# A change to a kernel

A Trainium2 kernel in Tile for eight cores. Each change is traced through the code before it is run; then its result is given, and at the end why.

## The inputs

From the reference program:

~~~python
kernel_name = 'mk_early_fusion_d1_tok_img1024_r4_c85035'
~~~

The reference program's inputs, by name, type and shape, before any split over the cores:

~~~text
x: bfloat16 [8, 3, 96, 96]
txt: bfloat16 [8, 128, 256]
L0_tok_w: bfloat16 [256, 768]
L0_tok_b: bfloat16 [256]
L0_tok_cls_token: bfloat16 [256]
L0_tok_pos: bfloat16 [37, 256]
L0_attn_W_qkv: bfloat16 [768, 256]
L0_attn_W_o: bfloat16 [256, 256]
L0_ffn_router_w: bfloat16 [256, 8]
L0_ffn_router_b: bfloat16 [8]
L0_ffn_w1: bfloat16 [8, 256, 2048]
L0_ffn_b1: bfloat16 [8, 2048]
L0_ffn_w2: bfloat16 [8, 1024, 256]
L0_ffn_b2: bfloat16 [8, 256]
~~~

## The kernel

This version passes the check below. Parts that the changes do not touch are left out, as marked.

~~~python
import ml_dtypes
import numpy as np
import concourse.bass as bass
from concourse import mybir
from concourse.kernels.custom_comms.operand import get_peer_info
from concourse.libnrt import PhysicalAddress, logical_to_physical_core_id
F32 = mybir.dt.float32
BF = mybir.dt.bfloat16
F16 = mybir.dt.float16
I32 = mybir.dt.int32
U32 = mybir.dt.uint32
ALU = mybir.AluOpType
ACTF = mybir.ActivationFunctionType
AX = mybir.AxisListType
GROUPS = [list(range(8))]
NA = 37
NB = 128
NT = 165
CAP = 48
NS = 8 * CAP
KT3 = CAP // 16
HEAD = 32
NM = 2 * HEAD + 4
ROUNDS = -(-NT // CAP)
EPS = 1e-5
def input_shard_spec():
    ax = ("core_a", "core_b", "hbm")
    return {
        "x": (ax, None, None, None),
        "txt": (ax, None, None),
        "L0_ffn_w1": (ax, None, None),
        "L0_ffn_b1": (ax, None),
        "L0_ffn_w2": (ax, None, None),
        "L0_ffn_b2": (ax, None),
    }
def _constants():
    ident = np.eye(128, dtype=np.float32)
    r = np.arange(128)
    swap = np.zeros((128, 128), np.float32)
    swap[r ^ 1, r] = 1.0
    perm = np.zeros((128, 36), np.float32)
    for c in range(3):
        for h in range(6):
            for k in range(2):
                perm[c * 12 + h * 2 + k, c * 12 + k * 6 + h] = 1.0
    sel = np.zeros((128, 128), np.float32)
    sel[np.arange(NA), np.arange(NA)] = 1.0
    sel[37, 0] = 1.0
    sel[38, 1:NA] = 1.0
    before = (r[:, None] < r[None, :]).astype(np.float32)
    fold = ((r[:, None] // 32 == r[None, :] // 32) & (r[:, None] % 16 == r[None, :] % 16)).astype(np.float32)
    mask1 = (r[:, None] <= r[None, :]).astype(np.float32)
    mask2 = np.zeros((128, NA), np.float32)
    mask2[:NA] = np.arange(NA)[:, None] <= np.arange(NA)[None, :]
    row = np.zeros((128, 64), np.float32)
    row[0, 16:24] = row[0, 24:32] = CAP * np.arange(8)
    expect = np.broadcast_to(np.array([16.0, 16.0, 0.0, NT], np.float32), (128, 4))
    ident = np.concatenate([ident, perm], axis=1)
    ci = np.concatenate([swap, sel], axis=1).astype(ml_dtypes.bfloat16)
    cb = np.concatenate([fold, mask1, mask2, row, expect, before], axis=1).astype(ml_dtypes.bfloat16)
    inv = 10000.0 ** (np.arange(0, 16, 2, dtype=np.float64) / 16)
    ang = np.arange(NT, dtype=np.float64)[None, :] / inv[:, None]
    cs = np.zeros((128, NT), np.float64)
    for p in range(128):
        q = p % 32
        if q < 16:
            cs[p] = np.cos(ang[q // 2])
        else:
            cs[p] = np.sin(ang[(q - 16) // 2]) * (-1.0 if q % 2 == 0 else 1.0)
    return ci, cb, cs.astype(np.float32), ident
def to_first(tc, cc, moves):
    for arm in tc.SwitchCoreId([mybir.EngineType.Pool], n=128):
        rank = arm.logical % 8
        pas = [
            PhysicalAddress.from_phys(
                logical_to_physical_core_id(arm.logical - rank + q, arm.node_id_4), node_id=arm.pa.node_id
            )
            for q in range(8)
        ]
        peer = get_peer_info(pas[rank], pas[0])
        for dst, src, sem in moves:
            cc.remote_dma(
                dst[:, rank, :],
                src,
                remote_sem=sem,
                pid=peer.peer_pid,
                routing_id=peer.peer_routing_id,
                dma_engine_mask=peer.peer_dma_mask,
            )
        if rank == 0:
            for dst, src, sem in moves:
                cc.wait_inc(sem, sum(get_peer_info(q, pas[0]).peer_dma_mask.bit_count() for q in pas), acquire=[dst])
def kernel(tc, ins, outs):
    nc = tc.nc
    out = outs[0]
    ci_np, cb_np, cf_np, id_np = _constants()
    ci_d = nc.inline_tensor(ci_np, name="consti")
    cb_d = nc.inline_tensor(cb_np, name="constb")
    cf_d = nc.inline_tensor(cf_np, name="constf")
    id_d = nc.inline_tensor(id_np, name="constd")
    ib_d = nc.inline_tensor(id_np.astype(ml_dtypes.bfloat16), name="conste")
    V, S, G, T = nc.vector, nc.scalar, nc.gpsimd, nc.tensor
    with tc.sbuf_pool(name="sb", bufs=1) as sb, tc.sbuf_pool(name="wk", bufs=2) as wk, tc.psum_pool(
        name="keep", bufs=1
    ) as keep:
        h2p = keep.tile([128, 2, 256], F32, name="h2p")
        lgp = keep.tile([128, 512], F32, name="lgp")
        rx = sb.tile([128, 10, NM], BF, name="rx")
        rx2 = sb.tile([128, 257], BF, name="rx2")
        rxf = sb.tile([128, 8, 2 * CAP], BF, name="rxf")
        yr = sb.tile([128, KT3, 256], BF, name="yr")
        gB = sb.tile([128, 8, 256], BF, name="gB")
        gA = sb.tile([NA, 8, 256], BF, name="gA")
        ci = sb.tile([128, ci_np.shape[1]], BF, name="ci")
        idb = sb.tile([128, 164], BF, name="idb")
        cb = sb.tile([128, cb_np.shape[1]], BF, name="cb")
        cs = sb.tile([128, NT], F32, name="cs")
        pat = sb.tile([36, 8, 96], BF, name="pat")
        patP = sb.tile([36, 6, 8, 16], BF, name="patP")
        hx = sb.tile([128, 2, 256], BF, name="hx")
        wtok = sb.tile([128, 2, 768], BF, name="wtok")
        wqkv = sb.tile([128, 6, 256], BF, name="wqkv")
        wo = sb.tile([128, 2, 256], BF, name="wo")
        pcb = sb.tile([39, 256], BF, name="pcb")
        rw = sb.tile([128, 2, 8], BF, name="rw")
        rb = sb.tile([128, 8], BF, name="rb")
        w1 = sb.tile([128, 2, 2048], BF, name="w1")
        w2 = sb.tile([128, 8, 256], BF, name="w2")
        b1n = sb.tile([16, 128], BF, name="b1n")
        b2r = sb.tile([1, 256], BF, name="b2r")
        txt = hx[:, 0, :]
        tw, wq = ins["L0_tok_w"], ins["L0_attn_W_qkv"]
        def load_qkv(eng, a):
            eng.dma_start(
                out=wqkv[:, 2 * a : 2 * a + 2], in_=wq[256 * a : 256 * a + 256, :].rearrange("(c p) i -> p c i", p=128)
            )
        nc.sync.dma_start(out=wtok[:, 0, :], in_=tw[0:128, :])
        nc.scalar.dma_start(out=idb[:], in_=ib_d[:, :])
        nc.sync.dma_start(out=pat[:], in_=ins["x"][0].rearrange("c (a y) w -> (c a) y w", y=8))
        nc.scalar.dma_start(out=wtok[:, 1, :], in_=tw[128:256, :])
        nc.sync.dma_start(out=ci[:], in_=ci_d[:, :])
        load_qkv(nc.sync, 1)
        nc.sync.dma_start(out=txt, in_=ins["txt"][0, :, :])
        load_qkv(nc.sync, 0)
        load_qkv(nc.sync, 2)
        nc.sync.dma_start(out=cs[:], in_=cf_d[:, :])
        nc.sync.dma_start(out=cb[:], in_=cb_d[:, :])
        nc.sync.dma_start(out=wo[:], in_=ins["L0_attn_W_o"][:, :].rearrange("(c p) i -> p c i", p=128))
        nc.sync.dma_start(out=rw[:], in_=ins["L0_ffn_router_w"][:, :].rearrange("(c p) e -> p c e", p=128))
        nc.sync.dma_start(out=rb[:], in_=ins["L0_ffn_router_b"][:].unsqueeze(0).broadcast_to([128, 8]))
        nc.sync.dma_start(out=b1n[:], in_=ins["L0_ffn_b1"][0, :].rearrange("(c p) -> c p", p=128))
        nc.sync.dma_start(out=b2r[:], in_=ins["L0_ffn_b2"][:, :])
        nc.sync.dma_start(out=w1[:], in_=ins["L0_ffn_w1"][0, :, :].rearrange("(c p) f -> p c f", p=128))
        nc.sync.dma_start(out=w2[:], in_=ins["L0_ffn_w2"][0, :, :].rearrange("(c p) d -> p c d", p=128))
        nc.gpsimd.dma_start(out=pcb[0:NA, :], in_=ins["L0_tok_pos"][:, :])
        nc.gpsimd.dma_start(out=pcb[37:38, :], in_=ins["L0_tok_cls_token"][:].unsqueeze(0))
        nc.gpsimd.dma_start(out=pcb[38:39, :], in_=ins["L0_tok_b"][:].unsqueeze(0))
        ident = idb[:, 0:128]
        perm = idb[0:36, 128:164]
        swap = ci[:, 0:128]
        sel = ci[0:39, 128:256]
        fold = cb[:, 0:128]
        mask1 = cb[:, 128:256]
        mask2 = cb[:, 256 : 256 + NA]
        o_ = 256 + NA
        initrow = cb[0:1, o_ : o_ + 64]
        expect = cb[:, o_ + 64 : o_ + 68]
        before = cb[:, o_ + 68 : o_ + 196]
        S.preload_act_table_set("natural_log_exp_and_others")
        dz = sb.tile([128, 512], BF, name="dz")
        V.memset(dz[:], 0.0)
        epst = sb.tile([128, 1], F32, name="epst")
        V.memset(epst[:], EPS)
        patT = sb.tile([128, 6, 128], BF, name="patT")
        V.memset(patT[:], 0.0)
        ones = sb.tile([128, 128], BF, name="ones")
        V.memset(ones[:], 1.0)
        v12 = sb.tile([128, 2, 16, 17], BF, name="v12")
        V.memset(v12[:, :, :, 16], 1.0)
        v1, v2 = v12[:, 0], v12[:, 1]
        bad = sb.tile([128, 4], F32, name="bad")
        hall = sb.tile([128, 2, 256], F32, name="hall")
        fin = sb.tile([128, 2, 256], BF, name="fin")
        xnT = sb.tile([128, 2, 256], BF, name="xnT")
        G.memset(xnT[:, :, NT:], 0.0)
        qT = sb.tile([128, 4, NT], BF, name="qT")
        kT = sb.tile([128, 4, 256], BF, name="kT")
        G.memset(kT[:, :, NT:], 0.0)
        pt1 = sb.tile([128, 4, 4, NT], BF, name="pt1")
        pt2 = sb.tile([128, 4, 4, 128], BF, name="pt2")
        G.memset(pt2[:, :, :, 0:91], 0.0)
        iota = sb.tile([128, KT3, 8, 16], F16, name="iota")
        G.iota(
            iota[:],
            pattern=[[16, KT3], [CAP, 8], [1, 16]],
            base=0,
            channel_multiplier=0,
            allow_small_or_imprecise_dtypes=True,
        )
        iotm = sb.tile([128, 32], F16, name="iotm")
        G.iota(
            iotm[:], pattern=[[1, 32]], base=-1024, channel_multiplier=0, allow_small_or_imprecise_dtypes=True
        )
        first32 = sb.tile([1, 128], BF, name="first32")
        G.memset(first32[:], 0.0)
        G.memset(first32[:, 0:32], 1.0)
        b2z = sb.tile([1, 260], BF, name="b2z")
        G.memset(b2z[:], 0.0)
        xn2 = sb.tile([128, 2, 257], BF, name="xn2")
        G.memset(xn2[:], 1.0)
        def rstd_of(var_ap, n, name):
            e = wk.tile([128, n], F32, name=name + "e")
            S.activation(e[:], var_ap, ACTF.Ln, bias=epst[:])
            r = wk.tile([128, n], F32, name=name + "r")
            S.activation(r[:], e[:], ACTF.Exp, scale=-0.5)
            return r
        wkT = sb.tile([128, 2, 2, 16, 32], BF, name="wkT")
        wvT = sb.tile([128, 2, 256], BF, name="wvT")
        woT = sb.tile([128, 2, 256], BF, name="woT")
        wtT = sb.tile([128, 6, 256], BF, name="wtT")
        worh = sb.tile([128, 2, 8], BF, name="worh")
        rwc = sb.tile([128, 2, 8], F32, name="rwc")
        rwh = sb.tile([128, 2, 2, 8], BF, name="rwh")
        b1T = sb.tile([128, 16], F32, name="b1T")
        hlo = sb.tile([128, 256], BF, name="hlo")
        sums = sb.tile([128, 2, 2, 8], F32, name="sums")
        on = sb.tile([128, 2, 2, 8, 16], BF, name="on")
        oT = sb.tile([128, 2, 2, 128], BF, name="oT")
        hT = sb.tile([128, 3, 2, 128], BF, name="hT")
        h2s = sb.tile([128, 128], F32, name="h2s")
        def warm(tile2d, n, cols):
            for _ in range(n):
                T.matmul(tile2d[:, 0:cols], lhsT=dz[:, 0:128], rhs=dz[:, 0:cols], start=True, stop=True)
        main = tc.manual_schedule(
# ... lines 235 to 237 left out
        with tc.psum_pool(name="pa", bufs=6, reuse_waits="tile") as ps:
            def mm(shape, name, dt=F32):
                return ps.tile(shape, dt, name=name, tag="mm")
            warm(h2p[:].rearrange("p a b -> p (a b)"), 5, 512)
            V.tensor_copy(patP[:].rearrange("p w y x -> p y w x"), pat[:].rearrange("p y (w x) -> p y w x", x=16))
            def tok_weights(dd):
                tiles = []
                for kk in range(2):
                    p = mm([128, 3, 128], "wtp", BF)
                    for k in range(3):
                        f = (3 * kk + k) * 128
                        T.transpose(p[:, k, :], wtok[:, dd, f : f + 128], ident)
                    tiles.append(p)
                return tiles
            def tok_evac(dd, kk, tiles, copy):
                copy(
                    wtT[:, 3 * kk : 3 * kk + 3, dd * 128 : (dd + 1) * 128], tiles[kk][:]
                )
# ... lines 256 to 279 left out
            def stats(src, sfx):
                st = wk.tile([128, 6], F32, name="st1" + sfx)
                mv = wk.tile([128, 2], F32, name="mv1" + sfx)
                V.bn_stats(st[:], src)
                V.bn_aggr(mv[:], st[:])
                return mv, rstd_of(mv[:, 1:2], 1, "ln1" + sfx)
            def normal(src, mv, r):
                xn = wk.tile([128, 256], BF, name="xn")
                V.tensor_scalar(xn[:], src, mv[:, 0:1], r[:, 0:1], op0=ALU.subtract, op1=ALU.mult)
                return xn
            def turn(xn):
                p = mm([128, 2, 128], "xnp", BF)
                for c in range(2):
                    T.transpose(p[:, c, :], xn[:, c * 128 : (c + 1) * 128], ident)
                return p
            def qk_weights(qk, ii):
                p = mm([128, 4, 4, 32], "wqkp", BF)
                for oc in range(2):
                    src = wqkv[:, qk * 2 + oc, ii * 128 : (ii + 1) * 128]
                    to = p[:, :, 2 * oc : 2 * oc + 2, :].rearrange("p j i d -> p i j d")
                    T.transpose(to[:, :, :, 0:16], src, ident)
                    T.transpose(to[:, :, :, 16:32], src, swap)
                return lambda copy: copy(wkT[:, ii, qk], p[:].rearrange("p j i d -> p (j i) d"))
            def square_weights(w, dst, copy):
                p = mm([128, 2, 256], "wvop", BF)
                for ii in range(2):
                    for oc in range(2):
                        T.transpose(p[:, ii, oc * 128 : (oc + 1) * 128], w[:, oc, ii * 128 : (ii + 1) * 128], ident)
                copy(dst[:], p[:])
# ... lines 309 to 321 left out
            square_weights(wqkv[:, 4:6, :], wvT, S.copy)
            csb = cs[:].unsqueeze(1).broadcast_to([128, 2, NT])
            def qk_mm(qk, jj):
                p = mm([128, 2, NT], "qkp")
                for j in range(2):
                    for ii in range(2):
                        T.matmul(
                            p[:, j, :],
                            lhsT=wkT[:, ii, qk, 4 * (2 * jj + j) : 4 * (2 * jj + j) + 4, :],
                            rhs=xnT[:, ii, 0:NT],
                            start=(ii == 0),
                            stop=(ii == 1),
                        )
                return p
            def k_mul(p):
                kk = wk.tile([128, 2, NT], BF, name="kk")
                V.tensor_mul(kk[:], p[:], csb)
                return kk
            def k_fold(kk, jj):
                p = mm([128, 2, NT], "kfp")
                T.matmul(p[:], lhsT=fold, rhs=kk[:], start=True, stop=True)
                S.copy(kT[:, 2 * jj : 2 * jj + 2, 0:NT], p[:])
            def values():
                p = mm([128, 2, 16, 16], "vp")
                for t in range(2):
                    for ii in range(2):
                        T.matmul(
                            p[:, t],
                            lhsT=xnT[:, ii, 128 * t : 128 * t + 128],
                            rhs=wvT[:, ii, :],
                            start=(ii == 0),
                            stop=(ii == 1),
                        )
                return p
# ... lines 356 to 368 left out
        with tc.psum_pool(name="pb", bufs=2, reuse_waits="tile") as ps:
            def scores(g):
                rows = slice(32 * g, 32 * g + 32)
                p = ps.tile([128, 2, 512], F32, name="sp")
# ... lines 373 to 390 left out
            def masks(j):
                n = 4 if j < 3 else 2
                for a in range(0, 4, n):
                    V.tensor_mul(
                        pt1[:, j, a : a + n, 0:128],
                        pt1[:, j, a : a + n, 0:128],
                        mask1.unsqueeze(1).broadcast_to([128, n, 128]),
                    )
                V.tensor_mul(pt2[:, j, :, 91:], pt2[:, j, :, 91:], mask2.unsqueeze(1).broadcast_to([128, 4, NA]))
            def mix(j, o):
                for i in range(4):
                    h = 4 * j + i
                    b, a = o[:, 0, h % 8, :], o[:, 1, h % 8, :]
                    T.matmul(a, lhsT=pt1[:, j, i, 0:128], rhs=v1[:, h, :], start=True, stop=True)
                    T.matmul(b, lhsT=pt1[:, j, i, NA:NT], rhs=v1[:, h, :], start=True, stop=False)
                    T.matmul(b, lhsT=pt2[:, j, i, :], rhs=v2[:, h, :], start=False, stop=True)
            def inverse(o):
                r = wk.tile([128, 2, 8], F32, name="rec")
                V.reciprocal(r[:], o[:, :, :, 16])
                return r
            def keep_sums(half, o):
                S.copy(sums[:, half], o[:, :, :, 16])
            def normalise(half, o, r):
                V.tensor_mul(on[:, :, half], o[:, :, :, 0:16], r[:].unsqueeze(3).broadcast_to([128, 2, 8, 16]))
            def out_turn(half, copy):
                p = ps.tile([128, 2, 128], BF, name="oTp", tag="sp")
                for t in range(2):
                    T.transpose(p[:, t, :], on[:, t, half].rearrange("p h d -> p (h d)"), ident)
                copy(oT[:, half], p[:])
            def project(half):
                for t in range(2):
                    T.matmul(
                        h2p[:, t, :],
                        lhsT=oT[:, half, t, :],
                        rhs=woT[:, half, :],
                        start=False,
                        stop=(half == 1),
                        skip_group_check=True,
                    )
            def route_o(half):
                for t in range(2):
                    T.matmul(
                        lgp[:, t * 8 : t * 8 + 8],
                        lhsT=oT[:, half, t, :],
                        rhs=worh[:, half, :],
                        start=False,
                        stop=(half == 1),
                        skip_group_check=True,
                    )
            def fill(n):
                for _ in range(n):
                    T.matmul(
                        h2p[:, 0, :], lhsT=dz[:, 0:128], rhs=dz[:, 0:256], start=False, stop=False, skip_group_check=True
                    )
            hTp = ps.tile([128, 3, 2, 128], BF, name="hTp", tag="o")
            o0 = ps.tile([128, 2, 8, 17], F32, name="o0", tag="o")
            scores(0)
            scores(1)
            T.matmul(lgp[:, 0:64], lhsT=ones[0:1, :], rhs=initrow, start=True, stop=False, skip_group_check=True)
            rwp = lgp[:, 40:48]
            for c in range(2):
                T.matmul(rwp, lhsT=ones[:], rhs=rw[:, c, :], start=False, stop=(c == 1), skip_group_check=True)
            rwm = wk.tile([128, 8], F32, name="rwms")
            V.tensor_scalar(rwm[:], rwp, 1.0 / 256, None, op0=ALU.mult)
            G.tensor_tensor(rwc[:], rw[:], rwm[:].unsqueeze(1).broadcast_to([128, 2, 8]), ALU.subtract)
            G.tensor_copy(rwh[:, :, 0, :], rwc[:])
            G.tensor_tensor(rwh[:, :, 1, :], rwc[:], rwh[:, :, 0, :], ALU.subtract)
            G.tensor_copy(hall[:, 0, :], txt)
            G.tensor_copy(b2z[:, 0:256], b2r[:])
            place = sb.tile([128, 128], BF, name="place")
            G.tensor_scalar(place[:], ident, -1024.0, None, op0=ALU.mult)
            G.tensor_tensor(place[:], place[:], before, ALU.add)
            G.memset(gB[:], 0.0)
            G.memset(gA[:], 0.0)
# ... lines 465 to 478 left out
            o1 = ps.tile([128, 2, 8, 17], F32, name="o1", tag="o")
            wop = ps.tile([128, 2, 256], BF, name="wop", tag="sp")
# ... lines 481 to 491 left out
            for oc in range(2):
                for hl in range(2):
                    for c in range(2):
                        T.matmul(
                            lgp[:, 48 + 8 * c : 56 + 8 * c],
                            lhsT=wo[:, oc, c * 128 : (c + 1) * 128],
                            rhs=rwh[:, oc, hl, :],
# ... lines 499 to 502 left out
            fill(3)
            S.copy(worh[:], lgp[:, 48:64].rearrange("p (c e) -> p c e", c=2))
            normalise(1, o1, inverse(o1))
            out_turn(1, V.tensor_copy)
# ... lines 507 to 512 left out
            for t, s, hl in ((0, 0, 0), (0, 0, 1), (1, 1, 0), (1, 1, 1), (1, 2, 0)):
                for c in range(2):
                    T.matmul(
                        lgp[:, t * 8 : t * 8 + 8],
                        lhsT=hT[:, s, c, :],
                        rhs=rwh[:, c, hl, :],
# ... lines 519 to 522 left out
        with tc.collective(
            replica_groups=GROUPS, shared_outs=[rx[:], rx2[:], yr[:], gB[:], gA[:]], sems=9
        ) as cc, tc.psum_pool(name="pc", bufs=4, reuse_waits="tile") as ps:
            st = wk.tile([128, 2, 6], F32, name="st2")
            mv = sb.tile([128, 2, 2], F32, name="mv2")
            lg = sb.tile([128, 2, 8], F32, name="lg")
            oh = sb.tile([128, 2, 8], BF, name="oh")
            dst = wk.tile([128, 2], F32, name="dst")
            pm = sb.tile([128, 2, KT3, 8, 16], BF, name="pm")
            tx = sb.tile([128, 8, NM], BF, name="tx")
            tx2 = sb.tile([128, 257], BF, name="tx2")
            def dummies(n, cols=256):
                p = ps.tile([128, 512], F32, name="dump", tag="ga")
                warm(p, n, cols)
            ys = [ps.tile([128, 256], F32, name="y%d" % k, bufs=1) for k in range(2)]
            p = ps.tile([128, 16], BF, name="b1p", tag="ga")
            T.transpose(p[:], b1n[:], ident[0:16, 0:16])
            S.copy(b1T[:], p[:])
            for y in ys:
                T.matmul(y[:], lhsT=ones[0:1, :], rhs=b2r[:], start=True, stop=False, skip_group_check=True)
            dummies(14)
            for t in range(2):
                V.bn_stats(st[:, t, :], h2p[:, t, :])
            for t in range(2):
                V.bn_aggr(mv[:, t, :], st[:, t, :])
            r = rstd_of(mv[:, :, 1], 2, "ln2")
            for half in range(2):
                sm = sums[:, half].rearrange("p a b -> p (a b)")
                gz = wk.tile([128, 16], F32, name="gz")
                gz2 = wk.tile([128, 16], F32, name="gz2")
                V.tensor_scalar(gz[:], sm, 1e-20, None, op0=ALU.is_ge)
                V.scalar_tensor_tensor(
                    gz2[:], sm, 1e30, gz[:], op0=ALU.is_le, op1=ALU.mult, accum_out=bad[:, half : half + 1]
                )
            for t in range(2):
                V.scalar_tensor_tensor(
                    lg[:, t, :], lgp[:, 8 * t : 8 * t + 8], r[:, t : t + 1], rb[:], op0=ALU.mult, op1=ALU.add
                )
            nmr = wk.tile([128, 2], F32, name="nmr")
            V.scalar_tensor_tensor(nmr[:], mv[:, :, 0], -1.0, r[:], op0=ALU.mult, op1=ALU.mult)
            for t in range(2):
                S.activation(xn2[:, t, 0:256], h2p[:, t, :], ACTF.Identity, bias=nmr[:, t : t + 1], scale=r[:, t : t + 1])
            mx = wk.tile([128, 2], F32, name="mx")
            V.reduce_max(mx[:], lg[:], axis=AX.X)
            V.tensor_tensor(oh[:], lg[:], mx[:].unsqueeze(2).broadcast_to([128, 2, 8]), ALU.is_ge)
            for o_, l_, r_ in (
                (lgp[:, 16:24], before, oh[:, 0, :]),
                (lgp[:, 24:32], ones[:], oh[:, 0, :]),
                (lgp[:, 24:32], before[0:NA], oh[0:NA, 1, :]),
            ):
                T.matmul(o_, lhsT=l_, rhs=r_, start=False, stop=True, skip_group_check=True)
            for t in range(2):
                u = wk.tile([128, 8], F32, name="u8")
                V.scalar_tensor_tensor(
                    u[:], lgp[:, 16 + 8 * t : 24 + 8 * t], 0.0, oh[:, t, :], op0=ALU.add, op1=ALU.mult,
                    accum_out=dst[:, t : t + 1],
                )
            for t in range(2):
                V.tensor_scalar(pm[:, t], iota[:], dst[:, t : t + 1], None, op0=ALU.is_equal)
            dummies(2, 320)
            T.matmul(lgp[:, 32:40], lhsT=ones[:], rhs=oh[:, 0, :], start=False, stop=True, skip_group_check=True)
            T.matmul(lgp[:, 32:40], lhsT=ones[0:NA, :], rhs=oh[0:NA, 1, :], start=False, stop=True, skip_group_check=True)
            ov = wk.tile([128, 8], F32, name="ov")
            ov2 = wk.tile([128, 8], F32, name="ov2")
            V.tensor_scalar(ov[:], lgp[:, 32:40], float(CAP), 0.0, op0=ALU.is_gt, op1=ALU.add, accum_out=bad[:, 2:3])
            V.tensor_scalar(ov2[:], lgp[:, 32:40], 1.0, 0.0, op0=ALU.mult, op1=ALU.add, accum_out=bad[:, 3:4])
            V.tensor_copy(tx[:, :, 2 * HEAD :], bad[:].unsqueeze(1).broadcast_to([128, 8, 4]))
            xd = [ps.tile([128, 8, HEAD], F32, name="xdp%d" % c, tag="ga") for c in range(2)]
            for t, n in ((0, NB), (1, NA)):
                for c in range(2):
                    T.matmul(
                        xd[c][:],
                        lhsT=xn2[0:n, t, c * 128 : (c + 1) * 128],
                        rhs=pm[0:n, t, 0:2].rearrange("p k e s -> p e k s"),
                        start=(t == 0),
                        stop=(t == 1),
                    )
            x2p = ps.tile([128, 257], F32, name="x2p", tag="ga")
            for t, n in ((0, NB), (1, NA)):
                T.matmul(x2p[:], lhsT=pm[0:n, t, 2].rearrange("p e s -> p (e s)"), rhs=xn2[0:n, t, :], start=(t == 0), stop=(t == 1))
            for c in range(2):
                (S.copy if c == 1 else V.tensor_copy)(tx[:, :, c * HEAD : (c + 1) * HEAD], xd[c][:])
            V.tensor_copy(tx2[:], x2p[:])
            dum = wk.tile([1, 1], F32, name="dum")
            S.activation(dum[:], xn2[0:1, 1, 0:1], ACTF.Sigmoid)
            inc = cc.remote_dma_broadcast_einops(rx[:, 0:8, :], tx[:], remote_sem=cc.sems[0], rearrange="R P S F -> S P R F")
            inc2 = cc.remote_dma_broadcast_einops(rx2[:], tx2[:], remote_sem=cc.sems[6], rearrange="R (S p) f -> S (R p) f")
            cc.wait_inc(cc.sems[0], inc, acquire=[rx[:, 0:8, :]])
            cc.wait_inc(cc.sems[6], inc2, acquire=[rx2[:]])
            ne = wk.tile([128, 33], F32, name="ne")
            fl = wk.tile([128, 1], BF, name="fl")
            fi = sb.tile([1, 1], I32, name="fi")
            ysend = sb.tile([128, KT3, 256], BF, name="ysend")
            yo = lgp[:, 192:448]
            def up(f, k):
                e = 8 if k else 10
                n = 16 * e
                pp = ps.tile([128, 2, n], F32, name="ag", tag="ga")
                for ag in (1, 0):
                    for c in range(2):
                        T.matmul(
                            pp[:, ag],
                            lhsT=w1[:, c, ag * 1024 + f * 128 : ag * 1024 + (f + 1) * 128],
                            rhs=rx[:, 0:e, c * HEAD + 16 * k : c * HEAD + 16 * k + 16],
                            start=(c == 0),
                            stop=(c == 1),
                        )
                return pp
            def gate(f, k, pp):
                sg = wk.tile([128, 128 if k else 160], BF, name="sgx%d" % k, bufs=3)
                S.activation(sg[:], pp[:, 1], ACTF.Sigmoid, bias=b1T[:, 8 + f : 9 + f])
                ac = wk.tile([128, 128 if k else 160], BF, name="ac%d" % k, bufs=7 if k else 8)
                V.scalar_tensor_tensor(ac[:], pp[:, 0], b1T[:, f : f + 1], sg[:], op0=ALU.add, op1=ALU.mult)
                if k == 0:
                    wide.append(ac)
                ready.append(((f, k), ac))
            def down(f, k, ac):
                T.matmul(ys[k][:], lhsT=ac[:, 0:128], rhs=w2[:, f, :], start=False, stop=(f == 7), skip_group_check=True)
            wide, ready = [], []
            def down_rest(f0):
                for f in range(f0, f0 + 4):
                    g = slice(32 * (f - f0), 32 * (f - f0) + 32)
                    T.matmul(
                        yo[g],
                        lhsT=wide[f][:, 128:160],
                        rhs=w2[:, f, :],
                        start=False,
                        stop=(f0 == 4),
                        skip_group_check=True,
                    )
            S.copy(h2s[:], h2p[:, 0, 0:128])
            T.matmul(lgp[:, 192:452], lhsT=first32[:], rhs=b2z[:], start=True, stop=False, skip_group_check=True)
            pmT = sb.tile([128, KT3, 2, 128], BF, name="pmT")
            for i, k in enumerate((0, 2, 1)):
                p = ps.tile([128, 2, 128], BF, name="pmTp", tag="ga")
                for t in range(2):
                    T.transpose(p[:, t, :], pm[:, t, k].rearrange("p e s -> p (e s)"), ident)
                V.tensor_copy(pmT[:, i], p[:])
            dummies(5)
            posn = wk.tile([128, 1], F32, name="posn")
            pk = sb.tile([128, 32], BF, name="pk")
            pk4 = sb.tile([128, 4, 32], BF, name="pk4")
            pks = wk.tile([128, 1], F32, name="pks")
            pkT = sb.tile([128, 128], BF, name="pkT")
            def pack_place():
                T.matmul(lgp[:, 500:501], lhsT=place[:], rhs=rx2[:, 256:257], start=False, stop=True, skip_group_check=True)
                V.tensor_copy(posn[:], lgp[:, 500:501])
                V.tensor_scalar(pk[:], iotm[:], posn[:], 0.0, op0=ALU.is_equal, op1=ALU.add, accum_out=pks[:])
            def pack():
                for c in range(2):
                    T.matmul(
                        lgp[:, 128 + 32 * c : 160 + 32 * c],
                        lhsT=rx2[:, c * 128 : (c + 1) * 128],
                        rhs=pk[:],
                        start=False,
                        stop=True,
                        skip_group_check=True,
                    )
                S.copy(
                    rx[:, 8:10, 0 : 2 * HEAD].rearrange("p b (c k s) -> p c b k s", c=2, k=2)[:, :, :, 0, :],
                    lgp[:, 128:192].rearrange("p (c b s) -> p c b s", c=2, b=2),
                )
            def pack_turn():
                T.matmul(
                    lgp[:, 0:128], lhsT=pk4[:].rearrange("p a b -> p (a b)"), rhs=ident, start=False, stop=True,
                    skip_group_check=True,
                )
                V.tensor_copy(pkT[:], lgp[:, 0:128])
            order = [(f, 1) for f in range(4)] + [(f, 0) for f in range(8)] + [(f, 1) for f in range(4, 8)]
            def combine(i):
                T.matmul(cB[:], lhsT=pmT[:, i, 0, :], rhs=yr[:, i, 0:128], start=(i == 0), stop=(i == 2))
                for t, c0 in ((0, 128), (1, 0)):
                    T.matmul(
                        h2p[:, t, c0:],
                        lhsT=pmT[:, i, t, :],
                        rhs=yr[:, i, c0:],
                        start=False,
                        stop=(i == 2),
                        skip_group_check=True,
                    )
            ysc = wk.tile([128, 256], BF, name="ysc")
            yop = []
            def unpack_turn():
                yop.append(ps.tile([128, 256], F32, name="yop", tag="ga"))
                T.matmul(yop[0][:], lhsT=pkT[:], rhs=ysc[:], start=True, stop=True)
            def give_back(i, sem):
                inc = cc.remote_dma_broadcast_einops(
                    yr[:, i, :], ysend[:, i, :], remote_sem=cc.sems[sem], rearrange="R (S p) f -> S (R p) f"
                )
                cc.wait_inc(cc.sems[sem], inc, acquire=[yr[:, i, :]])
            def finish_one():
                (f, k), ac = ready.pop(0)
                if (f, k) == (3, 0):
                    down_rest(0)
                down(f, k, ac)
                if (f, k) == (7, 0):
                    V.tensor_copy(ysend[:, 0, :], ys[0][:])
            b0 = up(*order[0])
            pack_place()
            b1 = up(*order[1])
            gate(*order[0], b0)
            b2 = up(*order[2])
            b3 = up(*order[3])
            gate(*order[1], b1)
            gate(*order[2], b2)
            pack()
            gate(*order[3], b3)
            finish_one()
            finish_one()
            V.tensor_copy(pk4[:], pk[:].unsqueeze(1).broadcast_to([128, 4, 32]))
            for n, step in list(enumerate(order))[4:]:
                gate(*step, up(*step))
                if n < 13 and len(ready) > 4:
                    finish_one()
                if n == 7:
                    pack_turn()
                if n == 5:
                    V.tensor_tensor(
                        ne[:, 0:32].rearrange("p (a b) -> p a b", b=4),
                        rx[:, 0:8, 2 * HEAD :],
                        expect.unsqueeze(1).broadcast_to([128, 8, 4]),
                        ALU.not_equal,
                    )
                    V.scalar_tensor_tensor(
                        ne[:, 32:33], rx2[:, 256:257], 1.0, pks[:], op0=ALU.mult, op1=ALU.not_equal
                    )
                if n == 6:
                    V.reduce_max(fl[:], ne[:], axis=AX.X)
                if n == 9:
                    T.matmul(
                        lgp[:, 448:449], lhsT=ones[:], rhs=fl[:], start=False, stop=True, skip_group_check=True
                    )
                if n == 9:
                    V.tensor_scalar(fi[:], lgp[0:1, 448:449], 0.0, None, op0=ALU.is_gt)
            down_rest(4)
            S.copy(ysc[:], yo)
            while ready[0][0][1] == 0:
                finish_one()
            finish_one()
            unpack_turn()
            give_back(0, 2)
            S.copy(ysend[:, 1, :], yop[0][:])
            give_back(1, 8)
            while ready:
                finish_one()
            cB = ps.tile([128, 128], F32, name="cB", tag="ga")
            S.copy(ysend[:, 2, :], ys[1][:])
            give_back(2, 1)
            for i in range(2):
                combine(i)
            combine(2)
            AG = "R p f -> S p R f"
            V.tensor_add(fin[:, 0, 0:128], cB[:], h2s[:])
            S.copy(fin[:, 0, 128:], h2p[:, 0, 128:])
            S.copy(fin[0:NA, 1, :], h2p[0:NA, 1, :])
            main.__exit__(None, None, None)
            to_first(
                tc,
                cc,
                (
                    (gB[0:32], fin[0:32, 0, :], cc.sems[4]),
                    (gA[:], fin[0:NA, 1, :], cc.sems[3]),
                    (gB[32:80], fin[32:80, 0, :], cc.sems[5]),
                    (gB[80:128], fin[80:128, 0, :], cc.sems[7]),
                ),
            )
        def store():
            for eng, r0, r1 in ((nc.sync, 0, 32), (nc.scalar, None, None), (nc.sync, 32, 80), (nc.scalar, 80, 128)):
                if r0 is None:
                    eng.dma_start(out=out[:, 0:NA, :].rearrange("b p f -> p b f"), in_=gA[:])
                else:
                    eng.dma_start(out=out[:, NA + r0 : NA + r1, :].rearrange("b p f -> p b f"), in_=gB[r0:r1])
        store()
        flag = nc.values_load(fi[:], min_val=0, max_val=1)
        with tc.If(flag > 0):
            with tc.psum_pool(name="pf", bufs=1) as ps:
                identf = sb.tile([128, 128], F32, name="identf")
                nc.sync.dma_start(out=identf[:], in_=id_d[:, 0:128])
                iota8 = sb.tile([128, 8], F32, name="iota8")
                G.iota(iota8[:], pattern=[[1, 8]], base=0, channel_multiplier=0, allow_small_or_imprecise_dtypes=True)
                ebase = sb.tile([128, 8], F32, name="ebase")
                G.iota(ebase[:], pattern=[[CAP, 8]], base=0, channel_multiplier=0, allow_small_or_imprecise_dtypes=True)
                def tp(shape, dt, name):
                    return ps.tile(shape, dt, name=name, tag="tp")
                def mm(shape, name):
                    return ps.tile(shape, F32, name=name, tag="mm")
                for n, c0, nk, t in ((NA, 0, 128, 1), (128, NA, NT, 0)):
                    neg = wk.tile([128, NT], F32, name="neg")
# ... lines 811 to 820 left out
                    for h in range(16):
# ... lines 822 to 827 left out
                        s = wk.tile([128, NT], F32, name="fs")
                        V.tensor_add(s[0:n, 0:nk], p[0:n, 0:nk], neg[0:n, 0:nk])
                        m = wk.tile([128, 1], F32, name="fm")
                        V.reduce_max(m[0:n], s[0:n, 0:nk], axis=AX.X)
                        d = wk.tile([128, NT], F32, name="fd")
                        V.tensor_scalar(d[0:n, 0:nk], s[0:n, 0:nk], m[0:n], None, op0=ALU.subtract)
                        e = wk.tile([128, NT], BF, name="fe")
                        S.activation(e[0:n, 0:nk], d[0:n, 0:nk], ACTF.Exp, scale=0.25)
                        o = ps.tile([128, 17], F32, name="fo")
                        parts = [(0, 128, v1)] + ([(128, NA, v2)] if nk > 128 else [])
                        for a, (k0, kn, vt) in enumerate(parts):
                            pt = tp([128, 128], BF, "fpt")
                            T.transpose(pt[0:kn, 0:n], e[0:n, k0 : k0 + kn], ident[0:n, 0:n])
                            ps_ = wk.tile([128, 128], BF, name="fps")
# ... lines 842 to 849 left out
                        r = wk.tile([128, 1], F32, name="fr")
                        V.reciprocal(r[0:n], o[0:n, 16:17])
                        V.tensor_scalar(on[0:n, t, h // 8, h % 8, :], o[0:n, 0:16], r[0:n], None, op0=ALU.mult)
                for t in range(2):
                    p = tp([128, 2, 128], BF, "foT")
# ... lines 855 to 857 left out
                acc = sb.tile([128, 2, 256], F32, name="acc")
                V.memset(acc[:], 0.0)
                raw = wk.tile([128, 2, 8], F32, name="raw")
                V.memset(raw[:], 0.0)
                for t, n in ((0, NB), (1, NA)):
# ... lines 863 to 871 left out
                    hTf = wk.tile([128, 2, 128], F32, name="fhTs")
# ... lines 873 to 878 left out
                pos = sb.tile([128, 2], F32, name="fpos")
                txf = sb.tile([128, 8, 2 * CAP], BF, name="txf")
                eb = sb.tile([128, 2], F32, name="feb")
                for t in range(2):
                    V.scalar_tensor_tensor(lg[:, t, :], raw[:, t, :], r[:, t : t + 1], rb[:], op0=ALU.mult, op1=ALU.add)
                    m8 = wk.tile([128, 8], F32, name="m8")
                    V.max(m8[:], lg[:, t, :])
                    ix = wk.tile([128, 8], U32, name="ix")
                    V.max_index(ix[:], m8[:], lg[:, t, :])
                    xf = wk.tile([128, 1], F32, name="xf")
                    V.tensor_copy(xf[:], ix[:, 0:1])
                    V.tensor_scalar(oh[:, t, :], iota8[:], xf[:], None, op0=ALU.is_equal)
                    V.tensor_scalar(
                        xn2[:, t, 0:256], acc[:, t, :], mv[:, t, 0:1], r[:, t : t + 1], op0=ALU.subtract, op1=ALU.mult
                    )
                for t, n in ((0, NB), (1, NA)):
# ... lines 895 to 898 left out
                    for src, acc_ in ((p[0:n], pos), (ebase[0:n], eb)):
                        u = wk.tile([128, 8], F32, name="fu")
                        V.scalar_tensor_tensor(
                            u[0:n], src, 0.0, oh[0:n, t, :], op0=ALU.add, op1=ALU.mult, accum_out=acc_[0:n, t : t + 1]
                        )
                for rnd in range(ROUNDS):
                    for t, n in ((0, NB), (1, NA)):
                        d = wk.tile([128, 1], F32, name="fdd")
                        V.tensor_add(d[0:n], pos[0:n, t : t + 1], eb[0:n, t : t + 1])
                        for lim, op in ((CAP * rnd, ALU.is_lt), (CAP * (rnd + 1), ALU.is_ge)):
                            q = wk.tile([128, 1], F32, name="fdq")
                            V.tensor_scalar(q[0:n], pos[0:n, t : t + 1], float(lim), 1e5, op0=op, op1=ALU.mult)
                            V.tensor_add(d[0:n], d[0:n], q[0:n])
                        V.tensor_scalar(d[0:n], d[0:n], float(-CAP * rnd), None, op0=ALU.add)
                        V.tensor_scalar(pm[0:n, t], iota[0:n], d[0:n], None, op0=ALU.is_equal)
                    for c in range(2):
                        p = mm([128, NS], "fxd")
                        for t, n in ((0, NB), (1, NA)):
# ... lines 917 to 922 left out
                            )
                        V.tensor_copy(txf[:, :, c * CAP : (c + 1) * CAP], p[:].rearrange("p (e s) -> p e s", e=8))
                    with tc.collective(replica_groups=GROUPS, shared_outs=[rxf[:], yr[:]], sems=2) as cc:
                        inc = cc.remote_dma_broadcast_einops(
# ... lines 927 to 929 left out
                        fy = [ps.tile([128, 256], F32, name="fy%d" % k) for k in range(KT3)]
                        for f in range(8):
                            pp = {}
                            for ag in (1, 0):
                                pp[ag] = mm([128, NS], "fa") if ag else tp([128, NS], F32, "fg")
                                for c in range(2):
                                    T.matmul(
                                        pp[ag][:],
                                        lhsT=w1[:, c, ag * 1024 + f * 128 : ag * 1024 + (f + 1) * 128],
                                        rhs=rxf[:, :, c * CAP : (c + 1) * CAP].rearrange("p e (k s) -> p k e s", s=16),
                                        start=(c == 0),
                                        stop=(c == 1),
                                    )
                            sg = wk.tile([128, NS], BF, name="sg")
                            S.activation(sg[:], pp[1][:], ACTF.Sigmoid, bias=b1T[:, 8 + f : 9 + f])
                            ac = wk.tile([128, NS], BF, name="ac", bufs=4)
                            V.scalar_tensor_tensor(ac[:], pp[0][:], b1T[:, f : f + 1], sg[:], op0=ALU.add, op1=ALU.mult)
                            for k in range(KT3):
                                T.matmul(
# ... lines 949 to 981 left out
~~~

## The check

Each version is built for the chip and then run in the instruction-level simulator with its race detector on. The run must end, and the outputs must be finite and agree with the reference within bounds. A version can fail by a data race, a semaphore race, a deadlock, NaN or inf, wrong values, a read of memory that it has not written, or a refusal by the build. The simulator fills memory that was never written with NaN and refuses most reads of bytes that still belong to an earlier tile. Tile gives a tile its slot at its first write; tiles of one tag take their slots in the order in which the code first writes them, while other ready work may be reordered; a deadlock over slots is found when the kernel is built. The race detector takes semaphore waits and drains, with what follows from them, as order. Queue order serves between TensorE's matmuls and transposes, except in the row-tile case below; on another engine it does not order a compute instruction's write after an earlier compute instruction's read, whatever the distance. It also counts as data races, when nothing orders them, two engines on one PSUM bank and 32-partition quadrant, reads included; two matmuls from different row tiles of one tiling mode into one bank and quadrant; and two Pool instructions in which different Q7 cores both read or both write the same 16 partitions, the cores being counted from each operand's start partition. A wait on an engine's compute instruction covers its earlier compute instructions. Most reads of SBUF or PSUM bytes last written under another tensor's name are refused, padding included.

## Change 1, to the kernel above

~~~diff
--- before.py
+++ after.py
@@ -53,7 +53,7 @@
     mask2 = np.zeros((128, NA), np.float32)
     mask2[:NA] = np.arange(NA)[:, None] <= np.arange(NA)[None, :]
     row = np.zeros((128, 64), np.float32)
-    row[0, 16:24] = row[0, 24:32] = CAP * np.arange(8)
+    row[0, 16:24] = row[0, 24:32] = CAP * np.arange(8) + 14
     expect = np.broadcast_to(np.array([16.0, 16.0, 0.0, NT], np.float32), (128, 4))
     ident = np.concatenate([ident, perm], axis=1)
     ci = np.concatenate([swap, sel], axis=1).astype(ml_dtypes.bfloat16)
~~~

### Trace

1. The diff has one hunk, in `_constants()`. `row[0, 16:24] = row[0, 24:32] = CAP * np.arange(8) + 14` raises sixteen seed values by 14. They travel through `cb` and `initrow` into `lgp` columns 16 to 31. No shape, tag, semaphore or bank changes.

2. Is the seed still exact? `cb_np` is cast to bfloat16. The values become 14, 62, 110, 158, 206, 254, 302, 350. Above 256 bf16 has a step of 2, and 302 and 350 are even, so all eight are exact. The seed still enters through `T.matmul(lgp[:, 0:64], lhsT=ones[0:1, :], rhs=initrow, start=True ...`, a matmul, which the Trainium skill's page on PSUM names as the sound way to seed an accumulation. Legality is unchanged.

3. Who reads the columns? `V.scalar_tensor_tensor(u[:], lgp[:, 16 + 8 * t : 24 + 8 * t], ...accum_out=dst...)` gives dst = 48e + 14 + (earlier tokens of expert e). `pm[:, t]` is `iota == dst` with iota = 16k + 48e + s. The first token of expert 0 gets 14, so k=0, s=14. The third gets 16, so k=1, s=0. The nineteenth gets 32, so k=2, s=0. The 35th gets 48, which is expert 1, slot 0.

4. Does the overflow test see the shift? `lgp[:, 32:40]` holds plain counts, and `float(CAP), 0.0, op0=ALU.is_gt` tests count > 48. A count from 35 to 48 would therefore spill into the next expert unflagged (for expert 7, match no slot). Whether any count reaches 35 depends on the drawn data, so this remains possible rather than shown.

5. Does dispatch stay consistent? `tx` carries k=0,1 and `x2p` carries k=2, with `pmT` built from the same `pm` in order 0, 2, 1. Return and combination use the same slots, so a token in a shifted slot inside its expert's 48 comes back correctly.

6. What about the k=2 packing? Rank S receives 8 × 16 = 128 rows in `rx2`; column 256 is 1 for an occupied row, since `xn2` keeps 1 there. `place` gives posn = (occupied rows before) − 1024 for an occupied row. `iotm` covers −1024 to −993, thus 32 packed places. The 33rd occupied row matches nothing: `pks` is 0 where `rx2[:, 256:257]` is 1, `ne[:, 32:33]` becomes 1, and `fi` becomes 1.

7. How many rows arrive now? Formerly only tokens beyond 32 per source and expert; now those beyond 18. There are 8 × 165 = 1320 tokens and 64 source-expert pairs, a mean of 20.6. Even with perfect balance the excess is 1320 − 64 × 18 = 168 rows, 21 per expert. Pairs below 18 do not subtract, so ordinary spread adds: at a deviation near 4.3 the mean excess per pair is about 3.3, or 26 to 27 per expert. An expert with a total around 175 passes 32, while one around 155 stays below. The drawn counts are not printed; a mixture over eight experts is the likely case.

8. Is the flag shared by all cores? The `rx[:, 0:8, 2 * HEAD :]` part of `ne` comes from values every core broadcasts, so all cores agree on it. The `rx2` part concerns only the rows of a core's own expert, by `"R (S p) f -> S (R p) f"`. `fl` is summed by `lhsT=ones[:]` over local partitions only, and `values_load(fi[:])` is local. No printed line spreads it to peers.

9. What follows from different flags? Inside `tc.If(flag > 0)` stands `with tc.collective(replica_groups=GROUPS, shared_outs=[rxf[:], yr[:]], sems=2)` with `remote_dma_broadcast_einops`. A core that enters needs contributions from all eight cores; one whose flag is 0 skips the block and sends nothing. The waits just after are partly left out, but the einops form is the one whose `inc` earlier feeds `wait_inc`. The entered core would stay waiting. Were every flag 1, the fallback would use its own `ebase` and `pos` without the shift, and be right; were every flag 0, the fast path would be right with counts up to 34.

10. Are there new ordering hazards? No access moved, so no new race or unwritten read arises.

11. Weighing: the likeliest event is an excess above 32 rows on some experts only, giving cores that disagree about the fallback collective, hence a hang. Second is a spill past slot 47, giving wrong values. A pass needs every expert at 32 or fewer, or all above. The forecast is a hang.

Verdict before the run: it deadlocks (chance of passing: 24 in 100).

### Result

The version failed with a semaphore race.

~~~text
concourse.bass_interp.WorkerRaceCondition: Worker process crashed during simulation: 3 (exit code 1), 4 (exit code 1), 5 (exit code 1), 8 (exit code 1)
Worker 3 raised bass_rust.SemaphoreRace: The program ends on core 2 but no engine of the core is ordered after these semaphore increments. Wait for each on core 2 before the program ends (a plain Pool drain also waits for Pool's own DMAs):
semaphore $255 monotonic_255: core 1 (I-2288) (incremented it to 18), core 6 (I-2288) (incremented it to 20), core 0 (I-2288) (incremented it to 22)
(The other workers' errors are in this exception's `raised`, and on stderr.)
~~~

## Why change 1 failed

Another version passed the same check. Against the failing version (the hunks that bear on the fault; 2 others are left out):

~~~diff
--- before.py
+++ after.py
@@ -20,7 +20,8 @@
 NS = 8 * CAP
 KT3 = CAP // 16
 HEAD = 32
-NM = 2 * HEAD + 4
+SHARED = 32
+NM = 2 * HEAD + 12
 ROUNDS = -(-NT // CAP)
 EPS = 1e-5
 def input_shard_spec():
@@ -586,7 +587,10 @@
             ov2 = wk.tile([128, 8], F32, name="ov2")
             V.tensor_scalar(ov[:], lgp[:, 32:40], float(CAP), 0.0, op0=ALU.is_gt, op1=ALU.add, accum_out=bad[:, 2:3])
             V.tensor_scalar(ov2[:], lgp[:, 32:40], 1.0, 0.0, op0=ALU.mult, op1=ALU.add, accum_out=bad[:, 3:4])
-            V.tensor_copy(tx[:, :, 2 * HEAD :], bad[:].unsqueeze(1).broadcast_to([128, 8, 4]))
+            V.tensor_scalar(
+                bad[:, 4:12], lgp[:, 32:40], float(-HEAD + 14), 0.0, op0=ALU.add, op1=ALU.max
+            )
+            V.tensor_copy(tx[:, :, 2 * HEAD :], bad[:].unsqueeze(1).broadcast_to([128, 8, 12]))
             xd = [ps.tile([128, 8, HEAD], F32, name="xdp%d" % c, tag="ga") for c in range(2)]
             for t, n in ((0, NB), (1, NA)):
                 for c in range(2):
@@ -662,12 +667,11 @@
             posn = wk.tile([128, 1], F32, name="posn")
             pk = sb.tile([128, 32], BF, name="pk")
             pk4 = sb.tile([128, 4, 32], BF, name="pk4")
-            pks = wk.tile([128, 1], F32, name="pks")
             pkT = sb.tile([128, 128], BF, name="pkT")
             def pack_place():
                 T.matmul(lgp[:, 500:501], lhsT=place[:], rhs=rx2[:, 256:257], start=False, stop=True, skip_group_check=True)
                 V.tensor_copy(posn[:], lgp[:, 500:501])
-                V.tensor_scalar(pk[:], iotm[:], posn[:], 0.0, op0=ALU.is_equal, op1=ALU.add, accum_out=pks[:])
+                V.tensor_scalar(pk[:], iotm[:], posn[:], None, op0=ALU.is_equal)
             def pack():
                 for c in range(2):
                     T.matmul(
@@ -739,14 +743,14 @@
                 if n == 5:
                     V.tensor_tensor(
                         ne[:, 0:32].rearrange("p (a b) -> p a b", b=4),
-                        rx[:, 0:8, 2 * HEAD :],
+                        rx[:, 0:8, 2 * HEAD : 2 * HEAD + 4],
                         expect.unsqueeze(1).broadcast_to([128, 8, 4]),
                         ALU.not_equal,
                     )
-                    V.scalar_tensor_tensor(
-                        ne[:, 32:33], rx2[:, 256:257], 1.0, pks[:], op0=ALU.mult, op1=ALU.not_equal
-                    )
+                    V.reduce_sum(rest[:], rx[:, 0:8, 2 * HEAD + 4 :].rearrange("p r e -> p e r"), axis=AX.X)
                 if n == 6:
+                    V.tensor_scalar(ne[:, 32:40], rest[:], float(SHARED), None, op0=ALU.is_gt)
+                if n == 7:
                     V.reduce_max(fl[:], ne[:], axis=AX.X)
                 if n == 9:
                     T.matmul(
~~~

The seed `CAP * np.arange(8) + 14` leaves 18 places, not 32, in chunks k=0 and k=1, so the nineteenth to thirty-fourth tokens go into `rx2`. A core packs only 32 such rows. Further rows make `ne[:, 32:33]` nonzero through `pks`, and hence its own `fi`. That test sees only the core's own expert. Likely cores 0, 1 and 6 therefore took `tc.If(flag > 0)` and sent, while core 2 did not: its semaphore stood at 16, then rose by 2 for each of them to 18, 20 and 22. The skipping arm waits for none of these increments, so the program ends unordered with them.

The repair broadcasts `lgp[:, 32:40]` less 18 (`float(-HEAD + 14)`), floored at 0, sums it over the ranks and tests `float(SHARED)`. Every core computes the same flag; the `pks` test goes. That cures the split, rather than silencing the check. The rule comes from the code and the message.

In the passing kernel the boundary was 32 tokens per source and expert, so likely no expert exceeded 32 packed rows.

A chip would be harmed too (not run): an entering core's round needs all eight senders, and skipping cores send nothing, so its announced count never arrives.

The trace in hindsight. Steps 6 to 9 reached the cause: the flag in `fi` is local and the collective is not. Step 9 then followed only the entering core ("would stay waiting") and no step asked what its sends do to the core that skips. Step 10, "No access moved, so no new race or unwritten read arises", is false: the collective under `tc.If(flag > 0)` now increments a semaphore on cores whose arm never waits for it. The printed `If` has no branch that does, and each entering core adds 2 at every receiver. Step 11 therefore ranked the hang first, although the skipping core reaches its end without needing any fallback send and the detector reports there.

Recounted, 1320 − 64 × 18 = 168 and 21 per expert hold. Step 4's spill is real for counts 35 to 48 and is still in the passing version, whose seed and `float(CAP)` test are unchanged; whether any data reach it was not run.

To carry over. When a change makes a fallback likelier, check that the flag guarding a collective is computed from values every core shares. If it is local, follow both the core that enters and the one that skips, whose end is not ordered after the peers' increments.
